# Four stacked graph neural network layers over batches of 128-node graphs

A Trainium2 kernel in raw Bass, and a series of changes to it. Each change is traced through the code, then its result is given.

The kernel takes the batch in groups of four graphs and runs a software pipeline of three stages: in turn `t`, stage 1 works on group `t + 2`, stage 2 on group `t + 1` and stage 3 on group `t`. Two turns stand before the steady state and two after it, and a `Fori` loop takes two turns per trip so that the slots of double buffers are fixed by parity. Five engines each run their own queue; matrix products go into eight PSUM tensors `bank[0]` to `bank[7]`, which ScalarE and VectorE empty. Every step has a semaphore that rises once per group, or twice for `row_inv`, and `now`, `was` and `old` counts order reads after writes and the reuse of buffers after their last read. Set-up work is ordered by `set_pool`, `set_dve`, `set_pe` and `set_act`.

## The inputs

The reference program's inputs, by name, type and shape:

~~~text
x: float32 [128, 128, 128]
adj: float32 [128, 128, 128]
L0_gnn_epsilon: float32 []
L0_gnn_W1: float32 [128, 512]
L0_gnn_b1: float32 [512]
L0_gnn_rms_weight: float32 [512]
L0_gnn_W2: float32 [512, 128]
L0_gnn_b2: float32 [128]
L1_gnn_w_se: float32 [3, 128]
L1_gnn_b_se: float32 [3]
L1_gnn_conv1_w: float32 [128, 128, 1]
L1_gnn_bn1_g: float32 [128]
L1_gnn_bn1_b: float32 [128]
L1_gnn_bn1_m: float32 [128]
L1_gnn_bn1_v: float32 [128]
L1_gnn_conv2_w: float32 [128, 128, 17]
L1_gnn_bn2_g: float32 [128]
L1_gnn_bn2_b: float32 [128]
L1_gnn_bn2_m: float32 [128]
L1_gnn_bn2_v: float32 [128]
L1_gnn_w_msg: float32 [128, 128]
L1_gnn_b_msg: float32 [128]
L1_gnn_w_ih: float32 [384, 256]
L1_gnn_b_ih: float32 [384]
L1_gnn_w_hh: float32 [384, 128]
L1_gnn_b_hh: float32 [384]
L2_gnn_W: float32 [128, 128]
L2_gnn_conv_w: float32 [4]
L2_gnn_conv_b: float32 [1]
L3_gnn_eps: float32 [1]
L3_gnn_W1: float32 [128, 256]
L3_gnn_b1: float32 [256]
L3_gnn_W2: float32 [256, 128]
L3_gnn_b2: float32 [128]
~~~

## The kernel

This version passes the check below. Parts that the changes do not touch are left out, as marked.

~~~python
from contextlib import ExitStack
from types import SimpleNamespace
import concourse.bass as bass
from concourse import mybir
F32 = mybir.dt.float32
F32R = mybir.dt.float32r
ALU = mybir.AluOpType
ACT = mybir.ActivationFunctionType
AX_X = mybir.AxisListType.X
P = 128
LN_EPS = 1e-5
RMS_EPS = 1e-6
BN_EPS = 1e-5
ROW_SUM_EPS = 1e-9
LEAKY_SLOPE = 0.2
STEPS = """
adj_t_ps at_eps at row_inv nb_ps agg_hi agg_lo h_ps0 h_ps1 h_ps2 h_ps3 h0 h1 h2 h3 sq0 sq1 sq2 sq3
sq01 sq23 sq_sum sq_ps ms r_rms r_ps hn0 hn1 hn2 hn3 th0 th1 th2 th3 s0 s1 s2 s3 row_sum
xb y0_ps y0 bn0 mv0 ve0 r0 x1_rows
x1_ps x1 x1_hi x1_lo msg_ps msg_pre msg pts_ps pts_r0 pts_l1 pts_r2 pts_l0 c1_ps hc_hi hc hc_lo
ghn_ps ghn dist_ps edge edge_adj nmp_ps xn_hi xn_lo c2_ps c2_res xc_hi xc xc_lo
r_gate_ps z_gate_ps n_gate_ps tr tz u v nn x_minus_n x_plus_n zq y1 y1_ps bn1 mv1 ve1 r1 x2_rows
x2_ps x2 ht_ps w3h w2h w1h w0h hop1_ps t2 hop2_ps t1 hop3_ps prop leaky y2 bn2 mv2 ve2 r2 x3_rows
x3b at3 agg3_ps agg3_hi agg3_lo z_ps0 z_ps1 z0 z1 y3_ps y3 bn3 mv3 ve3 r3 out_rows
""".split()
def after(engine, semaphore, count):
    if isinstance(count, int) and count <= 0:
        return
    engine.wait_ge(semaphore, count)
def turn_of(t, parity, stages, engine=None):
    at = [t + k for k in range(4)]
    if engine is not None:
        at = [engine.snap(a) for a in at]
    return SimpleNamespace(
        t=t, stages=stages, now1=at[3], was1=at[2], old1=at[1], now2=at[2], was2=at[1], old2=at[0],
        now3=at[1], was3=at[0], slot1=parity, slot2=1 - parity, slot3=parity)
def run_turns(engine, turn, groups):
    turn(turn_of(-2, 0, (1,)))
    turn(turn_of(-1, 1, (1, 2)))
    turn(turn_of(0, 0, (1, 2, 3)))
    turn(turn_of(1, 1, (1, 2, 3)))
    with engine.Fori(2, groups - 2, 2) as t:
        turn(turn_of(t, 0, (1, 2, 3), engine))
        turn(turn_of(t + 1, 1, (1, 2, 3), engine))
    turn(turn_of(groups - 2, 0, (2, 3)))
    turn(turn_of(groups - 1, 1, (3,)))
def graph_layers(nc, x, adj, out, w):
    B, N, D = x.shape
    G = 4
    GROUPS = B // G
    W = G * N
    assert N == P and D == P and GROUPS % 2 == 0
    H0 = w.L0_gnn_W1.shape[1] // P
    H3 = w.L3_gnn_W1.shape[1] // P
    TAPS = w.L1_gnn_conv2_w.shape[2]
    PAD = TAPS // 2
    NP = N + 2 * PAD
    CODES = w.L1_gnn_w_se.shape[0]
    CONV2, CONV1, SE = 0, TAPS, TAPS + 1
    IH = TAPS + 2
    HH = IH + 6
    MSG = HH + 3
    PROP = MSG + 1
    NT = PROP + 1
    assert NT < 8 * G
    with ExitStack() as ctx:
        def sb(name, shape, dt=F32):
            return ctx.enter_context(nc.sbuf_tensor(name, shape, dt))
        def rows(name, dt=F32):
            return sb(name, [P, G, P], dt)
        bank = [ctx.enter_context(nc.psum_tensor(f"bank{i}", [P, G, P], F32)) for i in range(8)]
        sem = SimpleNamespace(**{n: ctx.enter_context(nc.semaphore(n)) for n in STEPS})
        x_in = [ctx.enter_context(nc.semaphore(f"x_in{i}")) for i in range(2)]
        adj_in = [ctx.enter_context(nc.semaphore(f"adj_in{i}")) for i in range(2)]
        stored = [ctx.enter_context(nc.semaphore(f"stored{i}")) for i in range(2)]
        vectors_in = ctx.enter_context(nc.semaphore("vectors_in"))
        weights_in = ctx.enter_context(nc.semaphore("weights_in"))
        codes_in = ctx.enter_context(nc.semaphore("codes_in"))
        cleared = ctx.enter_context(nc.semaphore("cleared"))
        set_pool = ctx.enter_context(nc.semaphore("set_pool"))
        set_dve = ctx.enter_context(nc.semaphore("set_dve"))
        set_pe = ctx.enter_context(nc.semaphore("set_pe"))
        set_act = ctx.enter_context(nc.semaphore("set_act"))
        ident = sb("ident", [P, P])
        ones = sb("ones", [P, P])
        minus_half = sb("minus_half", [P, G])
        w1f = sb("w1f", [P, H0 * P])
        w1_hi = sb("w1_hi", [P, H0 * P], F32R)
        w1_lo = sb("w1_lo", [P, H0 * P], F32R)
        w2 = sb("w2", [P, H0, D])
        w31f = sb("w31f", [P, H3 * P])
        w31_hi = sb("w31_hi", [P, H3 * P], F32R)
        w31_lo = sb("w31_lo", [P, H3 * P], F32R)
        w32 = sb("w32", [P, H3, D])
        arena = sb("arena", [P, 5, G, P])
        assert P * TAPS <= 5 * G * P
        conv2_w = arena[:].rearrange("p a g n -> p (a g n)")[:, 0:P * TAPS].rearrange(
            "p (i k) -> p i k", k=TAPS)
        conv1_w = sb("conv1_w", [P, P])
        codes_w = sb("codes_w", [P, P])
        msg_w = sb("msg_w", [P, P])
        ih_w = sb("ih_w", [P, 3, 2, P])
        hh_w = sb("hh_w", [P, 3, P])
        prop_w = sb("prop_w", [P, P])
        wt_hi = sb("wt_hi", [P, NT, P], F32R)
        wt_lo = sb("wt_lo", [P, NT, P], F32R)
        wt_full = sb("wt_full", [P, 2, P])
# ... lines 108 to 118 left out
        def columns(name, count):
            return vector_cols[:, first_row[name]:first_row[name] + count]
# ... lines 121 to 190 left out
        def cols(tile):
            return tile[:].rearrange("p g n -> p (g n)")
        def over_graphs(tile):
            return tile[:].unsqueeze(1).to_broadcast([P, G, P])
# ... lines 195 to 197 left out
        def one_row(vector):
            n = vector.shape[0]
            return vector.rearrange("(a d) -> a d", a=1).to_broadcast([P, n])
        IDENT_SET = 3
        BN_POW = 4
        BN_VE = 1
        CONV_SCALED = 6
        WT_BANKS = -(-NT // G)
        SPLIT_ACT = WT_BANKS + 4
        DVE_SMALL = 17
        SPLIT_DVE = DVE_SMALL + WT_BANKS + 2
        def loads_of(T, engine):
            if isinstance(T.t, int):
                return 16 * ((T.t + 2) // 2 + 1)
            return engine.snap(8 * (T.t - T.slot1) + 32)
        block = ctx.enter_context(nc.Block())
        WEIGHT_LOADS = [
# ... lines 215 to 232 left out
        ALL_WEIGHTS = 16 * len(WEIGHT_LOADS)
        CODE_ROWS = (0, 32, 64)
        ALL_CODES = 16 * 2 * len(CODE_ROWS)
        @block.sync
        def _(sp):
            def load(group, slot, count):
# ... lines 239 to 243 left out
                sp.dma_start(x_rows[slot][:], x_dram[group]).then_inc(x_in[slot], 16)
            def turn(T):
                if 1 in T.stages:
                    load(T.t + 3, 1 - T.slot1, T.was1)
                if 3 in T.stages:
                    sp.wait_ge(sem.out_rows, T.now3)
                    sp.dma_start(out_dram[T.t], out_rows[T.slot3][:]).then_inc(stored[T.slot3], 16)
# ... lines 251 to 259 left out
            for tile, source in WEIGHT_LOADS:
                sp.dma_start(tile, source).then_inc(weights_in, 16)
            turn(turn_of(-2, 0, (1,)))
            turn(turn_of(-1, 1, (1, 2)))
            with sp.Fori(0, GROUPS - 4, 2) as t:
                turn(turn_of(t, 0, (1, 2, 3), sp))
                turn(turn_of(t + 1, 1, (1, 2, 3), sp))
            turn(turn_of(GROUPS - 4, 0, (1, 2, 3)))
            for t in (GROUPS - 3, GROUPS - 2, GROUPS - 1):
                turn(turn_of(t, t % 2, (3,)))
            for slot in range(2):
                sp.wait_ge(stored[slot], 16 * (GROUPS // 2))
        @block.tensor
        def _(pe):
            def split_product(psum, hi, lo, moving_hi, moving_lo, start, stop):
                pe.matmul(psum, hi, moving_hi, start=start, stop=False)
                pe.matmul(psum, hi, moving_lo, start=False, stop=False)
                return pe.matmul(psum, lo, moving_hi, start=False, stop=stop)
            def weight(k):
                return wt_hi[:, k, :], wt_lo[:, k, :]
            def transposes(psum, tile):
                for g in range(G):
                    last = pe.transpose(psum[:, g, :], tile[:, g, :], ident[:])
                return last
            def by_graph(psum, lhs, rhs):
                for g in range(G):
                    last = pe.matmul(psum[:, g, :], lhs(g), rhs(g), start=True, stop=True)
                return last
            def adj_t(T):
                pe.wait_ge(adj_in[T.slot1], T.loads)
                after(pe, sem.hn3, T.was1)
                transposes(bank[0], adj_rows[T.slot1]).then_inc(sem.adj_t_ps, 1)
# ... lines 292 to 310 left out
            def square_sums(T):
                pe.wait_ge(sem.sq_sum, T.now1)
                pe.wait_ge(sem.h2, T.now1)
                by_graph(bank[1], lambda g: sq_sum[:, g, :], lambda g: ones[:]).then_inc(sem.sq_ps, 1)
# ... lines 315 to 331 left out
            def x1_t(T):
                pe.wait_ge(sem.x1_rows, T.now2)
                after(pe, sem.tr, T.was2)
                transposes(bank[3], x1_rows).then_inc(sem.x1_ps, 1)
            def messages(T):
                pe.wait_ge(sem.x1, T.now2)
                after(pe, sem.tz, T.was2)
                by_graph(bank[4], lambda g: x1[:, g, :], lambda g: wt_full[:, 0, :]).then_inc(sem.msg_ps, 1)
            def codes(T):
# ... lines 341 to 343 left out
                split_product(cols(bank[5]), *weight(SE), cols(x1_hi), cols(x1_lo), True, True
                              ).then_inc(sem.pts_ps, 1)
            def conv1(T):
                pe.wait_ge(sem.x1_lo, T.now2)
                pe.wait_ge(sem.x1, T.now2)
                split_product(cols(bank[3]), *weight(CONV1), cols(x1_hi), cols(x1_lo), True, True
                              ).then_inc(sem.c1_ps, 1)
            def hidden_n(T):
                after(pe, sem.bn1, T.was2)
                after(pe, sem.x2_rows, T.was2)
                split_product(cols(bank[2]), *weight(HH + 2), cols(x1_hi), cols(x1_lo), True, True
                              ).then_inc(sem.ghn_ps, 1)
            def distances(T):
                pe.wait_ge(sem.pts_l0, T.now2)
                pe.wait_ge(sem.pts_r0, T.now2)
                pe.wait_ge(sem.pts_l1, T.now2)
                pe.wait_ge(sem.pts_r2, T.now2)
                pe.wait_ge(sem.msg_pre, T.now2)
                K = CODE_ROWS[2] + CODES
# ... lines 363 to 380 left out
            def gates_x(T):
                pe.wait_ge(sem.hc_hi, T.now2)
                pe.wait_ge(sem.hc, T.now2)
                split_product(cols(bank[3]), *weight(HH + 0), cols(x1_hi), cols(x1_lo), True, False)
            def gates_x_z(T):
                pe.wait_ge(sem.edge, T.now2)
                split_product(cols(bank[4]), *weight(HH + 1), cols(x1_hi), cols(x1_lo), True, False)
# ... lines 388 to 402 left out
            def y1_t(T):
                pe.wait_ge(sem.y1, T.now2)
                pe.wait_ge(sem.c2_res, T.now2)
                transposes(bank[2], y1).then_inc(sem.y1_ps, 1)
            def x2_t(T):
                pe.wait_ge(sem.x2_rows, T.now3)
                after(pe, sem.y3, T.was3)
                transposes(bank[6], x2_rows).then_inc(sem.x2_ps, 1)
            def prop_in(T):
                pe.wait_ge(sem.x2, T.now3)
                after(pe, sem.z1, T.was3)
                by_graph(bank[7], lambda g: x2[:, g, :], lambda g: wt_full[:, 1, :]).then_inc(sem.ht_ps, 1)
# ... lines 415 to 425 left out
            def gather3(T):
                pe.wait_ge(sem.x3_rows, T.now3)
                pe.wait_ge(sem.at3, T.now3)
                by_graph(bank[7], lambda g: x3_rows[:, g, :], lambda g: at3[:, g, :]).then_inc(sem.agg3_ps, 1)
# ... lines 430 to 437 left out
            def down3(T):
# ... lines 439 to 446 left out
                last.then_inc(sem.y3_ps, 1)
            def turn(T):
                one, two, three = (k in T.stages for k in (1, 2, 3))
                T.loads = loads_of(T, pe)
                if one: adj_t(T)
                if two: x1_t(T)
                if one: neighbours(T)
                if three: x2_t(T)
                if two: messages(T); codes(T)
                if three: prop_in(T)
                if two: conv1(T); hidden_n(T)
                if three: hop(T, 1)
                if two: gates_x(T); distances(T); gates_x_z(T); conv2(T, 0, 3)
                if three: hop(T, 2)
                if two: conv2(T, 3, 5)
                if three: hop(T, 3)
                if two: gather(T); conv2(T, 5, 8)
                if one: hidden(T, 0); hidden(T, 1)
                if two: conv2(T, 8, 10); gates_nmp(T)
                if one: hidden(T, 2)
                if two: conv2(T, 10, 12)
                if one: hidden(T, 3)
                if two: conv2(T, 12, 15)
                if three: gather3(T)
                if one: square_sums(T)
                if two: conv2(T, 15, TAPS)
                if three: hidden3(T, 0)
                if one: spread_rms(T)
                if three: hidden3(T, 1)
                if one: down(T, 0)
                if two: gates_conv(T)
                if one: down(T, 1); down(T, 2); down(T, 3)
                if three: down3(T)
                if two: y1_t(T)
            pe.wait_ge(vectors_in, 16 * len(vectors))
            pe.wait_ge(set_pool, IDENT_SET)
            pe.transpose(bank[7][:, G - 1, 0:VR], vector_rows[:], ident[0:VR, 0:VR]).then_inc(set_pe, 1)
            pe.wait_ge(weights_in, ALL_WEIGHTS)
# ... lines 485 to 489 left out
            for k, source in enumerate(sources):
                last = pe.transpose(bank[k // G][:, k % G, :], source, ident[:])
                if k % G == G - 1 or k == NT - 1:
                    last.then_inc(set_pe, 1)
            pe.wait_ge(set_act, SPLIT_ACT)
            pe.wait_ge(set_dve, SPLIT_DVE)
            run_turns(pe, turn, GROUPS)
        @block.scalar
        def _(act):
            def copy(out, in_):
                return nc.scalar.activation(out, in_, ACT.Copy)
# ... lines 501 to 508 left out
            def agg(T):
                act.wait_ge(sem.nb_ps, T.now1)
                after(act, sem.h_ps3, T.was1)
                copy(agg_hi[:], bank[1][:]).then_inc(sem.agg_hi, 1)
# ... lines 513 to 521 left out
            def tanh0(T, c):
                act.wait_ge((sem.hn0, sem.hn1, sem.hn2, sem.hn3)[c], T.now1)
                after(act, (sem.s0, sem.s1, sem.s2, sem.s3)[c], T.was1)
                nc.scalar.activation(th[c][:], hn[c][:], ACT.Tanh, scale=half_rms[:, c:c + 1]
                                     ).then_inc((sem.th0, sem.th1, sem.th2, sem.th3)[c], 1)
# ... lines 527 to 533 left out
            def points(T):
                act.wait_ge(sem.pts_ps, T.now2)
                after(act, sem.dist_ps, T.was2)
                r0, r1, r2 = (slice(a, a + CODES) for a in CODE_ROWS)
                nc.scalar.activation(pts_r[r0], bank[5][r0], ACT.Identity, bias=codes_b[r0]
                                     ).then_inc(sem.pts_r0, 1)
                nc.scalar.activation(pts_l[r1], bank[5][r1], ACT.Square, bias=codes_b[r1]
                                     ).then_inc(sem.pts_l1, 1)
                nc.scalar.activation(pts_r[r2], bank[5][r2], ACT.Square, bias=codes_b[r2]
                                     ).then_inc(sem.pts_r2, 1)
            def conv1_hi(T):
                act.wait_ge(sem.c1_ps, T.now2)
                after(act, sem.c2_ps, T.was2)
                nc.scalar.activation(hc_hi[:, :, PAD:PAD + N], bank[3][:], ACT.Relu, bias=bn_shift[:, 0:1]
                                     ).then_inc(sem.hc_hi, 1)
            def message(T):
                act.wait_ge(sem.msg_pre, T.now2)
                after(act, sem.nmp_ps, T.was2)
                nc.scalar.activation(msg[:], msg_pre[:], ACT.Relu).then_inc(sem.msg, 1)
# ... lines 553 to 557 left out
            def edges(T):
                act.wait_ge(sem.dist_ps, T.now2)
                after(act, sem.edge_adj, T.was2)
                nc.scalar.activation(edge[:], bank[4][:], ACT.Exp, scale=-1.0).then_inc(sem.edge, 1)
            def nmp_hi(T):
                act.wait_ge(sem.nmp_ps, T.now2)
                after(act, sem.z_gate_ps, T.was2)
                copy(xn_hi[:], bank[5][:]).then_inc(sem.xn_hi, 1)
# ... lines 566 to 585 left out
            def x2_cols(T):
                act.wait_ge(sem.x2_ps, T.now3)
                after(act, sem.ht_ps, T.was3)
                copy(x2[:], bank[6][:]).then_inc(sem.x2, 1)
# ... lines 590 to 598 left out
            def agg3(T):
                act.wait_ge(sem.agg3_ps, T.now3)
                after(act, sem.z_ps1, T.was3)
                copy(agg3_hi[:], bank[7][:]).then_inc(sem.agg3_hi, 1)
            def hidden3(T, c):
                act.wait_ge((sem.z_ps0, sem.z_ps1)[c], T.now3)
                after(act, sem.y3_ps, T.was3)
                nc.scalar.activation(z3[c][:], bank[6 + c][:], ACT.Relu, bias=b31_col[:, c:c + 1]
                                     ).then_inc((sem.z0, sem.z1)[c], 1)
            def turn(T):
                one, two, three = (k in T.stages for k in (1, 2, 3))
                if two: x1_parts(T)
                if one: agg(T)
                if three: x2_cols(T)
                if two: points(T)
                if three: multiples(T)
                if two: conv1_hi(T); message(T); hidden_n(T); edges(T)
                if one: a_t(T)
                if two: nmp_hi(T)
                if one: hidden(T, 0); hidden(T, 1); hidden(T, 2); hidden(T, 3)
                if three: agg3(T); hidden3(T, 0); hidden3(T, 1)
                if one: tanh0(T, 0)
                if two: conv_hi(T)
                if one: tanh0(T, 1)
                if two: gate_r(T)
                if one: tanh0(T, 2)
                if two: gate_z(T)
                if one: tanh0(T, 3)
                if two: gate_n(T)
            act.wait_ge(set_pe, 1)
            copy(vector_cols[:], bank[7][:, G - 1, 0:VR]).then_inc(set_act, 1)
            act.wait_ge(weights_in, ALL_WEIGHTS)
            copy(w1_hi[:], w1f[:]).then_inc(set_act, 1)
            copy(w31_hi[:], w31f[:]).then_inc(set_act, 1)
            for b in range(WT_BANKS):
                n = min(G, NT - b * G)
                act.wait_ge(set_pe, 1 + b + 1)
                copy(wt_hi[:, b * G:b * G + n, :], bank[b][:, 0:n, :]).then_inc(set_act, 1)
            k = MSG % G
            copy(wt_full[:], bank[MSG // G][:, k:k + 2, :]).then_inc(set_act, 1)
            act.wait_ge(set_dve, DVE_SMALL)
            act.wait_ge(codes_in, ALL_CODES)
            run_turns(act, turn, GROUPS)
        @block.vector
        def _(dve):
            V = nc.vector
            def norm_stats(k, y, y_ready, bn_done, mv_done, ve_done, count, was):
                dve.wait_ge(y_ready, count)
                for g in range(G):
                    last = V.bn_stats(stats[k][:, g, :], y[:, g, :])
                last.then_inc(bn_done, 1)
                dve.wait_ge(set_dve, SPLIT_DVE)
                dve.wait_ge(bn_done, count)
                after(dve, (sem.x1_rows, sem.x2_rows, sem.x3_rows, sem.out_rows)[k], was)
                for g in range(G):
                    last = V.bn_aggr(mv[k][:, g, :], stats[k][:, g, :])
                last.then_inc(mv_done, 1)
                dve.wait_ge(mv_done, count)
                V.tensor_scalar(ve[k][:], mv[k][:, :, 1], LN_EPS, None, ALU.add).then_inc(ve_done, 1)
            def a_t_eps(T):
                dve.wait_ge(sem.adj_t_ps, T.now1)
                after(dve, sem.nb_ps, T.was1)
                V.scalar_tensor_tensor(out=at_eps[:], in0=over_graphs(ident), scalar=eps0[:],
                                       in1=bank[0][:], op0=ALU.mult, op1=ALU.add).then_inc(sem.at_eps, 1)
            def row_sums(T):
                dve.wait_ge(adj_in[T.slot1], T.loads)
                after(dve, sem.prop, T.old1)
                V.tensor_reduce(row_sum[:], adj_rows[T.slot1][:], AX_X, ALU.add).then_inc(sem.row_sum, 1)
                dve.wait_ge(sem.row_sum, T.now1)
                V.tensor_scalar(row_sum_eps[:], row_sum[:], ROW_SUM_EPS, None, ALU.add
                                ).then_inc(sem.row_inv, 1)
                dve.wait_ge(sem.row_inv, T.twice1)
                V.reciprocal(row_inv[T.slot1][:], row_sum_eps[:]).then_inc(sem.row_inv, 1)
            def agg(T):
                dve.wait_ge(sem.agg_hi, T.now1)
                after(dve, sem.h_ps3, T.was1)
                V.tensor_tensor(agg_lo[:], bank[1][:], agg_hi[:].bitcast(F32), ALU.subtract
                                ).then_inc(sem.agg_lo, 1)
            def sum_squares(T):
                dve.wait_ge(sem.sq01, T.now1)
                dve.wait_ge(sem.sq23, T.now1)
                V.tensor_tensor(sq_sum[:], sq01[:], sq23[:], ALU.add).then_inc(sem.sq_sum, 1)
            def mean_square(T):
                dve.wait_ge(sem.sq_ps, T.now1)
                V.tensor_scalar(ms[:], bank[1][:, :, 0], 1.0 / (H0 * P), RMS_EPS, ALU.mult, ALU.add
                                ).then_inc(sem.ms, 1)
            def normalise(T, c):
                dve.wait_ge(sem.r_ps, T.now1)
                V.tensor_tensor(hn[c][:], bank[0][:], h[c][:], ALU.mult
                                ).then_inc((sem.hn0, sem.hn1, sem.hn2, sem.hn3)[c], 1)
            def silu(T, c):
                dve.wait_ge((sem.th0, sem.th1, sem.th2, sem.th3)[c], T.now1)
                V.scalar_tensor_tensor(out=s[c][:], in0=th[c][:], scalar=1.0, in1=hn[c][:],
                                       op0=ALU.add, op1=ALU.mult
                                       ).then_inc((sem.s0, sem.s1, sem.s2, sem.s3)[c], 1)
            def residual0(T):
                dve.wait_ge(sem.y0_ps, T.now1)
                dve.wait_ge(sem.xb, T.now1)
                after(dve, sem.x1_rows, T.was1)
                V.tensor_tensor(y0[:], bank[1][:], xb[:], ALU.add).then_inc(sem.y0, 1)
                norm_stats(0, y0, sem.y0, sem.bn0, sem.mv0, sem.ve0, T.now1, T.was1)
            def x1_low(T):
                dve.wait_ge(sem.x1, T.now2)
                after(dve, sem.z_gate_ps, T.was2)
                V.tensor_tensor(x1_lo[:], bank[3][:], x1_hi[:].bitcast(F32), ALU.subtract
                                ).then_inc(sem.x1_lo, 1)
            def message_bias(T):
                dve.wait_ge(sem.msg_ps, T.now2)
                after(dve, sem.msg, T.was2)
                V.tensor_tensor(msg_pre[:], bank[4][:], over_graphs(msg_row), ALU.add
                                ).then_inc(sem.msg_pre, 1)
            def points(T):
                dve.wait_ge(sem.pts_r0, T.now2)
                after(dve, sem.dist_ps, T.was2)
                V.tensor_scalar(pts_l[0:CODES], bank[5][0:CODES], codes_b[0:CODES], -2.0, ALU.add,
                                ALU.mult).then_inc(sem.pts_l0, 1)
            def conv1_full(T):
                dve.wait_ge(sem.hc_hi, T.now2)
                after(dve, sem.hc_lo, T.was2)
                V.tensor_scalar(hc[:], bank[3][:], bn_shift[:, 0:1], 0.0, ALU.add, ALU.max
                                ).then_inc(sem.hc, 1)
            def nmp_low(T):
                dve.wait_ge(sem.xn_hi, T.now2)
                after(dve, sem.z_gate_ps, T.was2)
                V.tensor_tensor(xn_lo[:], bank[5][:], xn_hi[:].bitcast(F32), ALU.subtract
                                ).then_inc(sem.xn_lo, 1)
            def conv_residual(T):
                dve.wait_ge(sem.c2_ps, T.now2)
                dve.wait_ge(sem.x1, T.now2)
                after(dve, sem.xc_hi, T.was2)
                V.tensor_tensor(c2_res[:], bank[2][:], x1[:], ALU.add).then_inc(sem.c2_res, 1)
                dve.wait_ge(sem.c2_res, T.now2)
                after(dve, sem.xc_lo, T.was2)
                V.tensor_scalar(xc[:], c2_res[:], bn_shift[:, 1:2], 0.0, ALU.add, ALU.max
                                ).then_inc(sem.xc, 1)
            def conv_low(T):
                dve.wait_ge(sem.xc, T.now2)
                dve.wait_ge(sem.xc_hi, T.now2)
                after(dve, sem.z_gate_ps, T.was2)
                V.tensor_tensor(xc_lo[:], xc[:], xc_hi[:].bitcast(F32), ALU.subtract
                                ).then_inc(sem.xc_lo, 1)
            def gate_n(T):
                dve.wait_ge(sem.tr, T.now2)
                dve.wait_ge(sem.ghn, T.now2)
                after(dve, sem.nn, T.was2)
                V.scalar_tensor_tensor(out=u[:], in0=tr[:], scalar=1.0, in1=ghn[:], op0=ALU.add,
                                       op1=ALU.mult).then_inc(sem.u, 1)
                dve.wait_ge(sem.u, T.now2)
                dve.wait_ge(sem.n_gate_ps, T.now2)
                V.tensor_tensor(v[:], bank[5][:], u[:], ALU.add).then_inc(sem.v, 1)
            def residual1(T):
                dve.wait_ge(sem.nn, T.now2)
                V.tensor_tensor(x_plus_n[:], x1[:], nn[:], ALU.add).then_inc(sem.x_plus_n, 1)
                dve.wait_ge(sem.x_minus_n, T.now2)
                dve.wait_ge(sem.tz, T.now2)
                after(dve, sem.y1_ps, T.was2)
                V.scalar_tensor_tensor(out=zq[:], in0=tz[:], scalar=1.0, in1=x_minus_n[:],
                                       op0=ALU.add, op1=ALU.mult).then_inc(sem.zq, 1)
                dve.wait_ge(sem.zq, T.now2)
                V.scalar_tensor_tensor(out=y1[:], in0=zq[:], scalar=0.5, in1=x_plus_n[:],
                                       op0=ALU.mult, op1=ALU.add).then_inc(sem.y1, 1)
            def norm1(T):
                norm_stats(1, bank[2], sem.y1_ps, sem.bn1, sem.mv1, sem.ve1, T.now2, T.was2)
            def apply1(T):
                dve.wait_ge(sem.r1, T.now2)
                after(dve, sem.x2_ps, T.was2)
                after(dve, sem.y2, T.was2)
                for g in range(G):
                    last = V.tensor_scalar(x2_rows[:, g, :], bank[2][:, g, :], mv[1][:, g, 0:1],
                                           rstd[1][:, g:g + 1], ALU.subtract, ALU.mult)
                last.then_inc(sem.x2_rows, 1)
            def hop(T, k):
                hop_ps = (sem.hop1_ps, sem.hop2_ps, sem.hop3_ps)[k - 1]
                to = (t2, t1, prop)[k - 1]
                dve.wait_ge(hop_ps, T.now3)
                dve.wait_ge((sem.w2h, sem.w1h, sem.w0h)[k - 1], T.now3)
                after(dve, (sem.hop2_ps, sem.hop3_ps, sem.y2)[k - 1], T.was3)
                dve.wait_ge(sem.row_inv, T.twice3)
# ... lines 777 to 782 left out
            def leaky_relu(T):
                dve.wait_ge(sem.prop, T.now3)
                V.scalar_tensor_tensor(out=leaky[:], in0=prop[:], scalar=LEAKY_SLOPE, in1=prop[:],
                                       op0=ALU.mult, op1=ALU.max).then_inc(sem.leaky, 1)
            def norm2(T):
                norm_stats(2, y2, sem.y2, sem.bn2, sem.mv2, sem.ve2, T.now3, T.was3)
# ... lines 789 to 798 left out
            def residual3(T):
                dve.wait_ge(sem.y3_ps, T.now3)
                dve.wait_ge(sem.x3b, T.now3)
                after(dve, sem.out_rows, T.was3)
                V.tensor_tensor(y3, bank[6][:], x3b, ALU.add).then_inc(sem.y3, 1)
                norm_stats(3, y3, sem.y3, sem.bn3, sem.mv3, sem.ve3, T.now3, T.was3)
            def turn(T):
                one, two, three = (k in T.stages for k in (1, 2, 3))
                T.loads = loads_of(T, dve)
                if isinstance(T.t, int):
                    T.twice1, T.twice3 = 2 * (T.t + 2) + 1, 2 * T.t + 2
                else:
                    T.twice1, T.twice3 = dve.snap(2 * T.t + 5), dve.snap(2 * T.t + 2)
                if one: a_t_eps(T)
                if two: x1_low(T)
                if one: agg(T)
                if two: message_bias(T); points(T); conv1_full(T)
                if three: a_t3(T); hop(T, 1); hop(T, 2); hop(T, 3); leaky_relu(T)
                if two: nmp_low(T)
                if one: row_sums(T)
                if three: norm2(T)
                if one: sum_squares(T); mean_square(T)
                if three: agg3(T)
                if one: normalise(T, 0); normalise(T, 1); silu(T, 0)
                if two: conv_residual(T); conv_low(T)
                if one: normalise(T, 2); silu(T, 1); normalise(T, 3); silu(T, 2); silu(T, 3)
                if two: gate_n(T)
                if one: residual0(T)
                if two: residual1(T)
                if three: residual3(T)
                if two: norm1(T); apply1(T)
            done = 0
            def step(instruction):
                nonlocal done
                instruction.then_inc(set_dve, 1)
                done += 1
            dve.wait_ge(weights_in, ALL_WEIGHTS)
            dve.wait_ge(set_act, 1)
            step(V.tensor_scalar(bn_ve[:], bn_v, BN_EPS, None, ALU.add))
            assert done == BN_VE
            dve.wait_ge(set_pool, BN_POW)
            step(V.tensor_tensor(bn_scale[:], bn_g, bn_r[:], ALU.mult))
            dve.wait_ge(set_dve, done)
            step(V.tensor_tensor(bn_ms[:], bn_m, bn_scale[:], ALU.mult))
            dve.wait_ge(set_dve, done)
            step(V.tensor_tensor(bn_shift[:], bn_b, bn_ms[:], ALU.subtract))
            step(V.tensor_scalar(conv1_w[:], conv1_w[:], bn_scale[:, 0:1], None, ALU.mult))
            step(V.tensor_scalar(conv2_w, conv2_w, bn_scale[:, 1:2], None, ALU.mult))
            assert done == CONV_SCALED
            step(V.tensor_scalar(half_rms[:], rms_col, 0.5, None, ALU.mult))
            dve.wait_ge(set_dve, done)
            for c in range(H0):
                step(V.tensor_scalar(w2[:, c, :], w2[:, c, :], half_rms[:, c:c + 1], None, ALU.mult))
            step(V.tensor_tensor(gate_b[:], gate_bi[:, 0:2], gate_bh[:, 0:2], ALU.add))
            dve.wait_ge(set_dve, done)
            step(V.tensor_scalar(half_gate_b[:], gate_b[:], 0.5, None, ALU.mult))
            step(V.tensor_scalar(half_bhn[:], gate_bh[:, 2:3], 0.5, None, ALU.mult))
            step(V.tensor_scalar(one_eps3[:], eps3[:], 1.0, None, ALU.add))
            step(V.memset(pts_l[CODE_ROWS[2]:CODE_ROWS[2] + CODES], 1.0))
            step(V.memset(pts_r[CODE_ROWS[1]:CODE_ROWS[1] + CODES], 1.0))
            assert done == DVE_SMALL
            dve.wait_ge(set_act, 3)
            step(V.tensor_tensor(w1_lo[:], w1f[:], w1_hi[:].bitcast(F32), ALU.subtract))
            step(V.tensor_tensor(w31_lo[:], w31f[:], w31_hi[:].bitcast(F32), ALU.subtract))
            for b in range(WT_BANKS):
                n = min(G, NT - b * G)
                dve.wait_ge(set_act, SPLIT_ACT if b == WT_BANKS - 1 else 3 + b + 1)
                step(V.tensor_tensor(wt_lo[:, b * G:b * G + n, :], bank[b][:, 0:n, :],
                                     wt_hi[:, b * G:b * G + n, :].bitcast(F32), ALU.subtract))
            assert done == SPLIT_DVE
            dve.wait_ge(set_dve, done)
            dve.wait_ge(set_pool, BN_POW)
            dve.wait_ge(codes_in, ALL_CODES)
            run_turns(dve, turn, GROUPS)
        @block.gpsimd
        def _(pool):
            Q = nc.gpsimd
            def power(k, ready, done, count, was, base, to):
                pool.wait_ge(ready, count)
                Q.tensor_tensor(to[:], base[:], minus_half[:], ALU.pow).then_inc(done, 1)
            def apply(k, y, to, r_done, done, count):
                pool.wait_ge(r_done, count)
                for g in range(G):
                    last = Q.tensor_scalar(to[:, g, :], y[:, g, :], mv[k][:, g, 0:1],
                                           rstd[k][:, g:g + 1], ALU.subtract, ALU.mult)
                last.then_inc(done, 1)
            def x_bias(T):
                pool.wait_ge(x_in[T.slot1], T.loads)
                after(pool, sem.y0, T.was1)
                Q.tensor_tensor(xb[:], x_rows[T.slot1][:], over_graphs(b2_row), ALU.add).then_inc(sem.xb, 1)
            def add_squares(T):
                pool.wait_ge(sem.sq0, T.now1)
                pool.wait_ge(sem.sq1, T.now1)
                Q.tensor_tensor(sq01[:], sq[0][:], sq[1][:], ALU.add).then_inc(sem.sq01, 1)
                pool.wait_ge(sem.sq2, T.now1)
                pool.wait_ge(sem.sq3, T.now1)
                Q.tensor_tensor(sq23[:], sq[2][:], sq[3][:], ALU.add).then_inc(sem.sq23, 1)
            def rms(T):
                power(0, sem.ms, sem.r_rms, T.now1, T.was1, ms, r_rms)
            def norm0(T):
                power(0, sem.ve0, sem.r0, T.now1, T.was1, ve[0], rstd[0])
                pool.wait_ge(set_pool, BN_POW)
                after(pool, sem.x1_ps, T.was1)
                apply(0, y0, x1_rows, sem.r0, sem.x1_rows, T.now1)
            def edge_weights(T):
                pool.wait_ge(sem.edge, T.now2)
                pool.wait_ge(sem.at, T.now2)
                after(pool, sem.nmp_ps, T.was2)
                Q.tensor_tensor(edge_adj[:], edge[:], at[T.slot2][:], ALU.mult).then_inc(sem.edge_adj, 1)
            def conv1_low(T):
                pool.wait_ge(sem.hc, T.now2)
                pool.wait_ge(sem.hc_hi, T.now2)
                after(pool, sem.c2_ps, T.was2)
                Q.tensor_tensor(hc_lo[:, :, PAD:PAD + N], hc[:], hc_hi[:, :, PAD:PAD + N].bitcast(F32),
                                ALU.subtract).then_inc(sem.hc_lo, 1)
            def minus(T):
                pool.wait_ge(sem.nn, T.now2)
                after(pool, sem.zq, T.was2)
                Q.tensor_tensor(x_minus_n[:], x1[:], nn[:], ALU.subtract).then_inc(sem.x_minus_n, 1)
            def norm1(T):
                power(1, sem.ve1, sem.r1, T.now2, T.was2, ve[1], rstd[1])
            def residual2(T):
                pool.wait_ge(sem.leaky, T.now3)
                after(pool, sem.x3_rows, T.was3)
                Q.tensor_tensor(y2, leaky[:], x2_rows[:], ALU.add).then_inc(sem.y2, 1)
            def norm2(T):
                power(2, sem.ve2, sem.r2, T.now3, T.was3, ve[2], rstd[2])
                pool.wait_ge(set_pool, BN_POW)
                after(pool, sem.agg3_ps, T.was3)
                apply(2, y2, x3_rows, sem.r2, sem.x3_rows, T.now3)
                pool.wait_ge(sem.x3_rows, T.now3)
                after(pool, sem.y3, T.was3)
                Q.tensor_tensor(x3b, x3_rows, over_graphs(b32_row), ALU.add).then_inc(sem.x3b, 1)
            def norm3(T):
                power(3, sem.ve3, sem.r3, T.now3, T.was3, ve[3], rstd[3])
                pool.wait_ge(set_pool, BN_POW)
                after(pool, stored[T.slot3], T.stores)
                apply(3, y3, out_rows[T.slot3], sem.r3, sem.out_rows, T.now3)
            def turn(T):
                one, two, three = (k in T.stages for k in (1, 2, 3))
                T.loads = loads_of(T, pool)
                if isinstance(T.t, int):
                    T.stores = 16 * (T.t // 2)
                else:
                    T.stores = pool.snap(8 * (T.t - T.slot3))
                if two: conv1_low(T); edge_weights(T)
                if three: residual2(T)
                if one: x_bias(T)
                if three: norm2(T)
                if one: add_squares(T); rms(T)
                if one and not two: norm0(T)
                if two: minus(T)
                if one and two: norm0(T)
                if three: norm3(T)
                if two: norm1(T)
            Q.memset(codes_w[:], 0.0).then_inc(cleared, 1)
            Q.memset(ident[:], 0.0).then_inc(set_pool, 1)
            pool.wait_ge(set_pool, 1)
            Q.affine_select(out=ident[:], in_=ident[:], compare_op=ALU.not_equal, fill=1.0, base=0,
                            pattern=[[-1, P]], channel_multiplier=1).then_inc(set_pool, 1)
            Q.memset(ones[:], 1.0)
            Q.memset(minus_half[:], -0.5)
            Q.memset(pts_l[:], 0.0)
            Q.memset(pts_r[:], 0.0)
            for tile in (hc_hi, hc_lo):
                Q.memset(tile[:, :, 0:PAD].bitcast(F32), 0.0)
                last = Q.memset(tile[:, :, PAD + N:NP].bitcast(F32), 0.0)
            last.then_inc(set_pool, 1)
            pool.wait_ge(set_dve, BN_VE)
            pool.wait_ge(set_pool, IDENT_SET)
            Q.tensor_tensor(bn_r[:], bn_ve[:], minus_half[:, 0:2], ALU.pow).then_inc(set_pool, 1)
            pool.wait_ge(weights_in, ALL_WEIGHTS)
            run_turns(pool, turn, GROUPS)
_INS = ['x', 'adj', 'L0_gnn_epsilon', 'L0_gnn_W1', 'L0_gnn_b1', 'L0_gnn_rms_weight', 'L0_gnn_W2',
        'L0_gnn_b2', 'L1_gnn_w_se', 'L1_gnn_b_se', 'L1_gnn_conv1_w', 'L1_gnn_bn1_g', 'L1_gnn_bn1_b',
        'L1_gnn_bn1_m', 'L1_gnn_bn1_v', 'L1_gnn_conv2_w', 'L1_gnn_bn2_g', 'L1_gnn_bn2_b',
        'L1_gnn_bn2_m', 'L1_gnn_bn2_v', 'L1_gnn_w_msg', 'L1_gnn_b_msg', 'L1_gnn_w_ih',
        'L1_gnn_b_ih', 'L1_gnn_w_hh', 'L1_gnn_b_hh', 'L2_gnn_W', 'L2_gnn_conv_w', 'L2_gnn_conv_b',
        'L3_gnn_eps', 'L3_gnn_W1', 'L3_gnn_b1', 'L3_gnn_W2', 'L3_gnn_b2']
def kernel(**inputs):
    import numpy as np
    import concourse.bacc as bacc
    from concourse.bass_utils import run_bass_kernel_spmd
    nc = bacc.Bacc("TRN2", target_bir_lowering=False, num_devices=1)
    arrays, args = {}, {}
    for name in _INS:
        a = np.ascontiguousarray(inputs[name])
        if name == 'L0_gnn_epsilon':
            a = a.reshape(1, 1)
        arrays[f"in_{name}"] = a
        args[name] = nc.dram_tensor(f"in_{name}", a.shape, mybir.dt.from_np(a.dtype),
                                    kind="ExternalInput").ap()
    out = nc.dram_tensor("out", inputs['x'].shape, F32, kind="ExternalOutput").ap()
    graph_layers(nc, args.pop('x'), args.pop('adj'), out, SimpleNamespace(**args))
    result = run_bass_kernel_spmd(nc, [arrays], core_ids=[0])
    return result.results[0]["out"]
~~~

## The check

Each version is built for the chip and then run in the instruction-level simulator with its race detector on. The run must end, and the outputs must be finite and agree with the reference within bounds. A version can fail by a data race (a PSUM bank conflict among them), a semaphore race, a deadlock, NaN or inf, wrong values, a read of memory that it has not written, or a refusal by the build. The simulator fills memory that was never written with NaN and refuses most reads of bytes that still belong to an earlier tile.

## Change 1, to the kernel above

~~~diff
--- before.py
+++ after.py
@@ -37,9 +37,7 @@
 def run_turns(engine, turn, groups):
     turn(turn_of(-2, 0, (1,)))
     turn(turn_of(-1, 1, (1, 2)))
-    turn(turn_of(0, 0, (1, 2, 3)))
-    turn(turn_of(1, 1, (1, 2, 3)))
-    with engine.Fori(2, groups - 2, 2) as t:
+    with engine.Fori(0, groups - 2, 2) as t:
         turn(turn_of(t, 0, (1, 2, 3), engine))
         turn(turn_of(t + 1, 1, (1, 2, 3), engine))
     turn(turn_of(groups - 2, 0, (2, 3)))
@@ -897,7 +895,6 @@
                 power(0, sem.ms, sem.r_rms, T.now1, T.was1, ms, r_rms)
             def norm0(T):
                 power(0, sem.ve0, sem.r0, T.now1, T.was1, ve[0], rstd[0])
-                pool.wait_ge(set_pool, BN_POW)
                 after(pool, sem.x1_ps, T.was1)
                 apply(0, y0, x1_rows, sem.r0, sem.x1_rows, T.now1)
             def edge_weights(T):
@@ -923,7 +920,6 @@
                 Q.tensor_tensor(y2, leaky[:], x2_rows[:], ALU.add).then_inc(sem.y2, 1)
             def norm2(T):
                 power(2, sem.ve2, sem.r2, T.now3, T.was3, ve[2], rstd[2])
-                pool.wait_ge(set_pool, BN_POW)
                 after(pool, sem.agg3_ps, T.was3)
                 apply(2, y2, x3_rows, sem.r2, sem.x3_rows, T.now3)
                 pool.wait_ge(sem.x3_rows, T.now3)
~~~

The change starts the `Fori` loop of `run_turns` at 0, so turns 0 and 1 run inside it with register counts, and removes the `set_pool` waits from `norm0` and `norm2`. Two things are to be checked: whether every count in turns 0 and 1, such as a `was3` of 0, suits its semaphore as a register, and whether `norm0` and `norm2` need no `set_pool` wait of their own.

`turn_of` snaps four sums. In turn 0 they are 0 to 3: `now1` is 3, `was1` 2, `old1` 1, `now2` 2, `was2` 1, `now3` 1 and `was3` 0. Turn 1 adds one to each. `8 * (T.t - T.slot1) + 32` is 32 in both turns, and so is `16 * ((T.t + 2) // 2 + 1)`; both forms of `T.stores` give 0. `after` skips an integer 0 but issues a wait for a register 0, which a semaphore meets from the start. The last trip has `t` at `groups - 4`, so no turn is lost or doubled.

`set_pool` rises four times: `ident` memset, `affine_select`, last memset, `bn_r`. `norm0` and `norm2` read `minus_half`, not `bn_r`. Pool waits for `IDENT_SET`, 3, before `bn_r`. By the Trainium skill's GPSIMD Engine Reference, each core takes instructions in turn and completion needs all eight cores, so `minus_half` is written by then. VectorE waits on `mv_done` before raising `ve0` or `ve2`, which covers `mv`; `sem.r0` and `sem.r2` cover `rstd`. Neither function lacks an order.

Verdict: it passes the check.

Result: the version passed the check.

## Change 2, on top of change 1

~~~diff
--- before.py
+++ after.py
@@ -706,7 +706,7 @@
                 V.tensor_tensor(msg_pre[:], bank[4][:], over_graphs(msg_row), ALU.add
                                 ).then_inc(sem.msg_pre, 1)
             def points(T):
-                dve.wait_ge(sem.pts_r0, T.now2)
+                dve.wait_ge(sem.pts_ps, T.now2)
                 after(dve, sem.dist_ps, T.was2)
                 V.tensor_scalar(pts_l[0:CODES], bank[5][0:CODES], codes_b[0:CODES], -2.0, ALU.add,
                                 ALU.mult).then_inc(sem.pts_l0, 1)
@@ -895,6 +895,7 @@
                 power(0, sem.ms, sem.r_rms, T.now1, T.was1, ms, r_rms)
             def norm0(T):
                 power(0, sem.ve0, sem.r0, T.now1, T.was1, ve[0], rstd[0])
+                pool.wait_ge(set_pool, BN_POW)
                 after(pool, sem.x1_ps, T.was1)
                 apply(0, y0, x1_rows, sem.r0, sem.x1_rows, T.now1)
             def edge_weights(T):
@@ -920,6 +921,7 @@
                 Q.tensor_tensor(y2, leaky[:], x2_rows[:], ALU.add).then_inc(sem.y2, 1)
             def norm2(T):
                 power(2, sem.ve2, sem.r2, T.now3, T.was3, ve[2], rstd[2])
+                pool.wait_ge(set_pool, BN_POW)
                 after(pool, sem.agg3_ps, T.was3)
                 apply(2, y2, x3_rows, sem.r2, sem.x3_rows, T.now3)
                 pool.wait_ge(sem.x3_rows, T.now3)
~~~

The change makes VectorE's `points` wait on `pts_ps` instead of `pts_r0`, and puts the `set_pool` waits back into `norm0` and `norm2`. Two things are to be checked: whether VectorE's read of `bank[5]` in `points` stays apart from ScalarE's reads of that bank, and whether the next matmul into `bank[5]` is ordered after both engines' reads.

`codes` on PE fills `bank[5]` and raises `pts_ps`. ScalarE's `points` reads `bank[5][r0]`, which `CODE_ROWS` starts at partition 0; `r1` and `r2` start at 32 and 64. VectorE's `points` reads `bank[5][0:CODES]`, also from partition 0. Both now wait for `pts_ps` at `T.now2` and for the previous group's `dist_ps`. In turn -1, the first with stage 2, the last ScalarE count VectorE has waited for is `agg_hi`, raised ahead of ScalarE's `points`. ScalarE's `points` does not wait for `pts_l0`. One PE increment therefore releases two reads of one bank in quadrant 0-31, with no order between them.

PE's `distances` waits for `pts_l0`, `pts_r0`, `pts_l1` and `pts_r2` first, so every matmul queued behind it follows all four reads. That direction holds.

The reads do not. The Trainium skill's page "PSUM — Partial Sum Buffer" counts a ScalarE read against a VectorE read of the same bank and quadrant as a collision, even on the same bytes: nothing arbitrates, and the readers can get wrong data.

Verdict: it fails with a data race.

Result: the version failed with a data race.

~~~text
PsumBankConflict: PSUM bank conflict (core 0): Activation READ(bank5) and the earlier DVE READ(bank5) both use PSUM bank 5, partitions 0-31, and nothing orders them: the earlier instruction is DVE instruction #57 and engine Activation is only synchronized with DVE instructions through #54. Two engines may not access one 2048-byte PSUM bank within the same 32-partition quadrant at the same time, reads included and whether or not their bytes overlap (here partitions 0-2 on DVE and 0-2 on Activation): the bank is one single-ported RAM per partition and the hardware does not arbitrate. On trn2 the NEFF runs to completion and NRT reports TRAINIUM_NC_ERROR_TYPE_PSUM_COLLISION (NRT_EXEC_COMPLETED_WITH_ERR, code 1004), a colliding read can return corrupted data and a colliding Activation or DVE write is mostly dropped; measured for every pairing of a PE write, an Activation read or write and a DVE read or write in one block, clean across quadrants and across banks. Order the two with a semaphore wait, or put them on different banks. (neuron-cc's scheduler fences such pairs, in a pass concourse does not run; Tile serializes the accesses to each PSUM bank.)
[cut]
~~~

## Change 3, on top of change 1

~~~diff
--- before.py
+++ after.py
@@ -860,7 +860,7 @@
             step(V.tensor_tensor(w31_lo[:], w31f[:], w31_hi[:].bitcast(F32), ALU.subtract))
             for b in range(WT_BANKS):
                 n = min(G, NT - b * G)
-                dve.wait_ge(set_act, SPLIT_ACT if b == WT_BANKS - 1 else 3 + b + 1)
+                dve.wait_ge(set_act, 3 + b + 1)
                 step(V.tensor_tensor(wt_lo[:, b * G:b * G + n, :], bank[b][:, 0:n, :],
                                      wt_hi[:, b * G:b * G + n, :].bitcast(F32), ALU.subtract))
             assert done == SPLIT_DVE
@@ -895,6 +895,7 @@
                 power(0, sem.ms, sem.r_rms, T.now1, T.was1, ms, r_rms)
             def norm0(T):
                 power(0, sem.ve0, sem.r0, T.now1, T.was1, ve[0], rstd[0])
+                pool.wait_ge(set_pool, BN_POW)
                 after(pool, sem.x1_ps, T.was1)
                 apply(0, y0, x1_rows, sem.r0, sem.x1_rows, T.now1)
             def edge_weights(T):
@@ -920,6 +921,7 @@
                 Q.tensor_tensor(y2, leaky[:], x2_rows[:], ALU.add).then_inc(sem.y2, 1)
             def norm2(T):
                 power(2, sem.ve2, sem.r2, T.now3, T.was3, ve[2], rstd[2])
+                pool.wait_ge(set_pool, BN_POW)
                 after(pool, sem.agg3_ps, T.was3)
                 apply(2, y2, x3_rows, sem.r2, sem.x3_rows, T.now3)
                 pool.wait_ge(sem.x3_rows, T.now3)
~~~

The change makes VectorE wait for `3 + b + 1` on `set_act` at every bank of the `wt_lo` loop, the last included, and puts back the `set_pool` waits in `norm0` and `norm2`. Two things are to be checked: whether `set_pool` reaches `BN_POW` before those waits, and whether the last `wt_lo` subtraction stays apart from ScalarE's `wt_full` copy in the PSUM banks they read.

`set_pool` gets its third increment from Pool's last memset, which lets PE transpose `vector_rows`; `set_pe` 1 then releases ScalarE's `vector_cols` copy, `set_act` 1 releases VectorE's `bn_ve`, and `BN_VE` releases Pool's `bn_r`, the fourth. Each engine does its part ahead of its own `run_turns`, so the restored waits for 4 are met.

ScalarE raises `set_act` three times, once more per bank after each `wt_hi` copy, and last for `wt_full`. `conv2(T, 15, TAPS)` and `assert NT < 8 * G` put `NT`, which is `TAPS + 13`, at 29 to 31, so `WT_BANKS` is 8 and `SPLIT_ACT` is 12. `MSG` and `PROP` are the last two transposes, and `k:k + 2` takes both from one bank, so `wt_full` reads `bank[7]`.

At `b` 7 VectorE now waits for 11, the `wt_hi` copy of `bank[7]`. ScalarE's next instruction is the `wt_full` copy, which raises 12. It has no wait on VectorE, and VectorE none on it. Both can read `bank[7]` over 128 partitions at once, which the Trainium skill's page "PSUM — Partial Sum Buffer" makes a collision.

Verdict: it fails with a data race.

Result: the version failed with a data race.

~~~text
PsumBankConflict: PSUM bank conflict (core 0): DVE READ(bank7) and the earlier Activation READ(bank7) both use PSUM bank 7, partitions 0-31, and nothing orders them: the earlier instruction is Activation instruction #12 and engine DVE is only synchronized with Activation instructions through #11. Two engines may not access one 2048-byte PSUM bank within the same 32-partition quadrant at the same time, reads included and whether or not their bytes overlap (here partitions 0-127 on Activation and 0-127 on DVE): the bank is one single-ported RAM per partition and the hardware does not arbitrate. On trn2 the NEFF runs to completion and NRT reports TRAINIUM_NC_ERROR_TYPE_PSUM_COLLISION (NRT_EXEC_COMPLETED_WITH_ERR, code 1004), a colliding read can return corrupted data and a colliding Activation or DVE write is mostly dropped; measured for every pairing of a PE write, an Activation read or write and a DVE read or write in one block, clean across quadrants and across banks. Order the two with a semaphore wait, or put them on different banks. (neuron-cc's scheduler fences such pairs, in a pass concourse does not run; Tile serializes the accesses to each PSUM bank.)
[cut]
~~~

## Change 4, to the kernel above

~~~diff
--- before.py
+++ after.py
@@ -923,7 +923,6 @@
                 Q.tensor_tensor(y2, leaky[:], x2_rows[:], ALU.add).then_inc(sem.y2, 1)
             def norm2(T):
                 power(2, sem.ve2, sem.r2, T.now3, T.was3, ve[2], rstd[2])
-                pool.wait_ge(set_pool, BN_POW)
                 after(pool, sem.agg3_ps, T.was3)
                 apply(2, y2, x3_rows, sem.r2, sem.x3_rows, T.now3)
                 pool.wait_ge(sem.x3_rows, T.now3)
@@ -931,7 +930,6 @@
                 Q.tensor_tensor(x3b, x3_rows, over_graphs(b32_row), ALU.add).then_inc(sem.x3b, 1)
             def norm3(T):
                 power(3, sem.ve3, sem.r3, T.now3, T.was3, ve[3], rstd[3])
-                pool.wait_ge(set_pool, BN_POW)
                 after(pool, stored[T.slot3], T.stores)
                 apply(3, y3, out_rows[T.slot3], sem.r3, sem.out_rows, T.now3)
             def turn(T):
~~~

The change removes GpSimd's `set_pool` waits from `norm2` and `norm3` and keeps the one in `norm0`. Two things are to be checked: whether an earlier wait on the same queue already covers all set-up work that `norm2` and `norm3` depend on, and whether `sem.r2` and `sem.r3` order each `apply` after the writes of `mv` and `rstd` it reads.

Pool's `turn` for -2 has stage 1 only, so `if one and not two: norm0(T)` runs there and waits for `set_pool` at `BN_POW`, 4. Turn -1 runs `norm0` again. `norm2` and `norm3` need stage 3, which starts in turn 0, behind both waits on the same queue. Every printed increment of `set_pool` raises it by one and nothing printed lowers it, so 4 stays reached, also in the last two turns, which have no stage 1. Of the tiles that Pool's set-up writes, these functions read only `minus_half`, whose memset precedes the third increment. The kept wait covers it.

For `mv[k]`, VectorE raises `mv_done` on the last `bn_aggr`, waits for it, and only then issues the instruction that raises `ve_done`. Pool's `power` waits for `sem.ve2` or `sem.ve3`, writes `rstd[k]` and raises `sem.r2` or `sem.r3` once per group; `apply` waits for that semaphore at `T.now3`. Reaching it means both tiles hold this group's values. In the other direction, VectorE's `bn_aggr` waits for `x3_rows` or `out_rows` at `was`, so no `mv` is overwritten under an `apply`.

Verdict: it passes the check.

Result: the version passed the check.
